# A change to a kernel

A Trainium2 kernel in Tile for eight cores. Each change is traced through the code before it is run; then its result is given, and at the end why.

## The kernel

This version passes the check below. Parts that the changes do not touch are left out, as marked.

~~~python
import contextlib
import numpy as np
import ml_dtypes
import concourse.bass as bass
from concourse import mybir
from concourse.libnrt import PhysicalAddress
from concourse.replica_groups import get_dma_mask_from_physical, logical_to_physical_core_id
BF = mybir.dt.bfloat16
F32 = mybir.dt.float32
ACT = mybir.ActivationFunctionType
ALU = mybir.AluOpType
NC8 = 8
ALL = [list(range(NC8))]
def input_shard_spec():
    return {}
def _tables():
    i = np.arange(128)
    ident = np.eye(128, dtype=np.float32)
    U = (i[:, None] > i[None, :]).astype(np.float32)
    V = (i[:, None] <= i[None, :]).astype(np.float32)
# ... lines 21 to 29 stand in the diff
    for r in range(NC8):
        core[r, :, 0] = float(r > 0)
        core[r, :, 1] = (jj < r)
        for k in range(NC8):
            core[r, k, 2:130] = ((jj < k) & (k < r))
    return cb, core
def kernel(tc, ins, outs):
    nc = tc.nc
    cb_np, core_np = _tables()
    cb_d = nc.inline_tensor(cb_np, name="k_cb")
    core_d = nc.inline_tensor(core_np, name="k_core")
    out = outs[0]
    x_d = ins["L0_attn_x"]
    pools = []
    def mkpool(**kw):
        p = tc.tile_pool(**kw)
        pools.append(p)
        return p.__enter__()
    cst = mkpool(name="cst", bufs=1)
    wk = mkpool(name="wk", bufs=1)
    act_pool = mkpool(name="actp", bufs=12)
    sg_pool = mkpool(name="sgp", bufs=3)
    ps = mkpool(name="ps", bufs=6, space=bass.MemoryType.PSUM)
    pa = mkpool(name="pa", bufs=1, space=bass.MemoryType.PSUM)
    dr = mkpool(name="dr", bufs=1, space=bass.MemoryType.DRAM)
    def psum(shape, dt=F32):
        return ps.tile(shape, dt, tag="b", name="psb")
    V = nc.vector
    S = nc.scalar
    G = nc.gpsimd
    T = nc.tensor
    def mm(o, l, r, start, stop):
        return T.matmul(o, l, r, start=start, stop=stop)
    SY = nc.sync
    BID = mybir.EngineType
    stack = contextlib.ExitStack()
    stack.enter_context(tc.manual_schedule(engines={BID.PE, BID.DVE, BID.Activation, BID.SP}))
    S.preload_act_table_set("natural_log_exp_and_others")
    cT = cst.tile([128, 2], BF, name="cT")
    S.dma_start(cT[:], ins["L0_c"][0, :].rearrange("(k p) -> p k", p=128))
    cw = cst.tile([128, 5, 4], BF, name="cw")
    S.dma_start(cw[:], ins["L0_attn_conv_w"][:, :].rearrange("(t p) k -> p t k", p=128))
    cbA = cst.tile([128, 192], BF, name="cbA")
    S.dma_start(cbA[:], cb_d[:, 0:192])
    ident = cbA[:, 0:128]
# ... lines 75 to 80 stand in the diff
    xt = wk.tile([128, 2, 256], BF, name="xt")
    SY.dma_start(xt[:], x_d[0, bass.ds(pid * 256, 256), :].rearrange("(t p) d -> p t d", p=128))
# ... lines 83 to 105 stand in the diff
    rw = cst.tile([128, 2, 64], BF, name="rw")
    SY.dma_start(rw[:], ins["L0_ffn_router_w"][:, :].rearrange("(p k) e -> p k e", k=2))
    swg = cst.tile([128, 2, 2, 256], BF, name="swg")
    SY.dma_start(swg[:], ins["L0_ffn_swg"][:, :, :].rearrange("s (p k) h -> p s k h", k=2))
    swu = cst.tile([128, 2, 2, 256], BF, name="swu")
# ... lines 111 to 124 stand in the diff
    for c in range(NCH):
        wgs.append(cst.tile([128, EC, 2, 64], BF, name=f"wg{c}"))
        wus.append(cst.tile([128, EC, 2, 64], BF, name=f"wu{c}"))
        wds.append(cst.tile([128, EC // 2, 256], BF, name=f"wd{c}"))
    def load_gu0(c):
        es = slice(c * EC, (c + 1) * EC)
        return [SY.dma_start(wgs[c][:], ins["L0_ffn_wg"][es, :, :].rearrange("e (p k) f -> p e k f", k=2))]
    def load_gu1(c):
        es = slice(c * EC, (c + 1) * EC)
        return [SY.dma_start(wus[c][:], ins["L0_ffn_wu"][es, :, :].rearrange("e (p k) f -> p e k f", k=2))]
    def load_gu(c):
        return load_gu0(c) + load_gu1(c)
    def load_d(c):
        es = slice(c * EC, (c + 1) * EC)
        return [SY.dma_start(wds[c][:], ins["L0_ffn_wd"][es, :, :].rearrange("(i a) f d -> (a f) i d", a=2))]
    acc = [pa.tile([128, 512], F32, name=f"acc{t}") for t in range(2)]
    warm = cst.tile([128, 512], BF, name="warm")
    V.memset(warm[:], 0.0)
# ... lines 143 to 154 stand in the diff
    V.reciprocal(csl[:, 2, :], csl[:, 1, :])
    cs = cst.tile([128, 2], BF, name="cs")
    V.tensor_mul(cs[:], csl[:, 2, :], cT[:])
    csb = cst.tile([128, 2, 128], BF, name="csb")
    md = cst.tile([128, 12], F32, name="md")
    mdp = cst.tile([128, 4], F32, name="mdp")
    def modmm(m, mps):
        sec = m // 2
        for k in range(2):
            if sec in (3, 4):
                l = wmod[:, k, sec * 256 + (m % 2):(sec + 1) * 256:2]
            else:
                l = wmod[:, k, m * 128:(m + 1) * 128]
            mm(mps[:, m:m + 1], l, cs[:, k:k + 1], k == 0, k == 1)
    dg = cst.tile([128, 4, 4, 128], BF, name="dg")
    dgx = cst.tile([128, 4, 192], BF, name="dgx")
    cwf = cst.tile([128, 5, 4], F32, name="cwf")
    def mkdg(eng, ft, k):
        o, i = (dg[:, ft, k, :], ident) if ft < 4 else (dgx[:, k, :], identx)
        if eng is S:
            S.mul(o, i, cwf[:, ft, k:k + 1])
        else:
            eng.tensor_scalar_mul(o, i, cwf[:, ft, k:k + 1])
    V.tensor_copy(cwf[:], cw[:])
    for k in range(4):
# ... lines 180 to 203 stand in the diff
    V.bn_aggr(ag1[:, 1, 0:2], st1[:, 1, :])
    V.bn_stats(st1[0:4, 2, :], xh[:])
    V.bn_aggr(ag1[0:4, 2, 0:2], st1[0:4, 2, :])
    S.activation(ag1[:, 0:2, 2], ag1[:, 0:2, 1], ACT.Ln, bias=epsb[:, 0:1])
    S.activation(ag1[:, 0:2, 3], ag1[:, 0:2, 2], ACT.Exp, scale=-0.5)
    S.activation(ag1[0:4, 2, 2:3], ag1[0:4, 2, 1:2], ACT.Ln, bias=epsb[0:4, 0:1])
    S.activation(ag1[0:4, 2, 3:4], ag1[0:4, 2, 2:3], ACT.Exp, scale=-0.5)
# ... lines 211 to 243 stand in the diff
        p = psum([128, 260])
        for kd in range(2):
            mm(p[:, 0:259], winT[:, kd, 512 + ft * 128:512 + (ft + 1) * 128], hT[:, kd, 1:260], kd == 0, kd == 1)
        up[ft] = p
    def uev(ft, eng):
        (S.copy if eng is S else V.tensor_copy)(ub[:, ft, 0:259], up[ft][:, 0:259])
# ... lines 250 to 280 stand in the diff
                mm(acc[t][:, ft * 128:(ft + 1) * 128], ub[:, ft, t * 128 + k:t * 128 + k + 128], dg[:, ft, k, :], False, k == 3 and ft == 3)
# ... lines 282 to 341 stand in the diff
        p = psum([128, 2, 256])
        for i in range(2):
            ft = i2 * 2 + i
# ... lines 345 to 361 stand in the diff
    mkxd(0, 0)
# ... lines 363 to 371 stand in the diff
            c = slice(hf * 256, hf * 256 + 256)
            mm(sp[:, c], Bs[:, t, :], xd[:, t, c], t == 1 and hf == 0, t == 0 and hf == 1)
    pBT = psum([64, 256], BF)
# ... lines 375 to 388 stand in the diff
        for d in ds:
            if len(stream) >= 3:
                gated(d, stream[-3].ins.name)
            if after is not None:
# ... lines 393 to 416 stand in the diff
    Gm = wk.tile([128, 384], BF, name="Gm")
# ... lines 418 to 433 stand in the diff
    M1 = wk.tile([128, 8, 128], BF, name="M1")
    sdo = wk.tile([128, 4, 256], BF, name="sdo")
    Cp = wk.tile([128, 4, 256], BF, name="Cp")
    for i2 in range(2):
        p = psum([128, 2, 256])
        for j in range(2):
            i = i2 * 2 + j
            for hh in range(2):
                q = slice(hh * 64, (hh + 1) * 64)
                h = 2 * i + hh
                mm(p[q, j, :], abf[:, 0, h:h + 1].to_broadcast([128, 64]), V1b, True, False)
                mm(p[q, j, 128:256], abf[:, 1, h:h + 1].to_broadcast([128, 64]), Vb, False, True)
        S.activation(sdo[:, i2 * 2:i2 * 2 + 2, :], p[:], ACT.Exp)
    for t in range(2):
        ts_ = slice(t * 128, (t + 1) * 128)
        G.tensor_mul(Cp[:, :, ts_], sdo[:, :, ts_], CT[:, ts_].unsqueeze(1).to_broadcast([128, 4, 128]))
    for hp in range(4):
        p = psum([128, 2, 256])
        for j in range(2):
            h = hp * 2 + j
            mm(p[:, j, :], aU[:, 0, h, :], V1b, True, False)
            mm(p[:, j, 128:256], abf[:, 1, h:h + 1].to_broadcast([128, 128]), Vb, False, True)
        S.activation(L0[:, hp * 2:hp * 2 + 2, :], p[:], ACT.Exp)
        if hp % 2:
            c = slice(hp * 2 - 2, hp * 2 + 2)
            V.tensor_mul(M0[:, c], L0[:, c], Gm[:, 0:256].unsqueeze(1).to_broadcast([128, 4, 256]))
    yps = [psum([128, 4, 128]) for _ in range(2)]
    sin_p = psum([128, 4, 64])
    sin = wk.tile([128, 4, 64], BF, name="sin")
    yf = wk.tile([128, 2, 4, 128], BF, name="yf")
    ysq = wk.tile([128, 2, 4, 128], BF, name="ysq")
    l1p = []
    for hq in range(2):
        p = psum([128, 4, 128])
        for j in range(4):
            mm(p[:, j, :], aU[:, 1, hq * 4 + j, :], Vb, True, True)
        S.activation(L1[:, hq * 4:hq * 4 + 4, :], p[:], ACT.Exp)
    for i in range(4):
# ... lines 472 to 478 stand in the diff
    woT = cst.tile([128, 4, 256], BF, name="woT")
    for t in range(2):
        for i in range(4):
            mm(yps[t][:, i, :], xD[:, t, i * 128:(i + 1) * 128], ident, i == 0, False)
    def ydiag(t, s_, m_):
        for i in range(4):
            for hh in range(2):
                h = i * 2 + hh
                mm(yps[t][hh * 64:(hh + 1) * 64, i, :], xdt[:, s_, h * 64:(h + 1) * 64], m_(h), False, False)
    def yoff(t):
        for i in range(4):
            for hh in range(2):
                q = slice(hh * 64, (hh + 1) * 64)
                mm(yps[t][q, i, :], sin[q, i, :], Cp[q, i, t * 128:(t + 1) * 128], False, i == 3)
    ydiag(0, 0, lambda h: M0[:, h, 0:128])
# ... lines 494 to 503 stand in the diff
            S.mul(woT[:, e2 * 2 + j, :], wop[e2][:, j, :], nwf[:, e2 * 2 + j:e2 * 2 + j + 1])
    for hq in range(2):
        c = slice(hq * 4, hq * 4 + 4)
        V.tensor_mul(M1[:, c], L1[:, c], Gm[:, 256:384].unsqueeze(1).to_broadcast([128, 4, 128]))
    V.tensor_mul(yf[:, 0], yps[0][:], sg[:, :, 0:128])
    V.tensor_mul(ysq[:, 0], yf[:, 0], yf[:, 0])
    ydiag(1, 0, lambda h: M0[:, h, 128:256])
    yoff_first = False
    ydiag(1, 1, lambda h: M1[:, h, :])
    yoff(1)
    V.tensor_mul(yf[:, 1], yps[1][:], sg[:, :, 128:256])
    V.tensor_mul(ysq[:, 1], yf[:, 1], yf[:, 1])
    z2 = wk.tile([128, 2, 256], BF, name="z2")
    rr = wk.tile([128, 2, 2], F32, name="rr")
    onec = onesb[:, 0:1]
    h2T = wk.tile([128, 2, 256], BF, name="h2T")
    st2 = wk.tile([128, 2, 6], F32, name="st2")
    ag2 = wk.tile([128, 2, 4], F32, name="ag2")
    x1 = wk.tile([128, 2, 256], F32, name="x1")
    op = [psum([128, 256]) for _ in range(2)]
    vps = [psum([128, 2]) for _ in range(2)]
    def vsum(t):
        for i in range(4):
            mm(vps[t][:, 0:1], ysq[:, t, i, :], onec, i == 0, i == 3)
    def oproj(t):
        for i in range(4):
            mm(op[t][:], yf[:, t, i, :], woT[:, i, :], i == 0, i == 3)
    def rstd(t):
        S.activation(rr[:, 0, t:t + 1], vps[t][:, 0:1], ACT.Ln, bias=epsb[:, 1:2], scale=1.0 / 512)
        S.activation(rr[:, 1, t:t + 1], rr[:, 0, t:t + 1], ACT.Exp, scale=-0.5)
    for t in range(2):
        oproj(t)
        vsum(t)
        rstd(t)
    for t in range(2):
        V.scalar_tensor_tensor(x1[:, t, :], op[t][:], rr[:, 1, t:t + 1], xt[:, t, :], ALU.mult, ALU.add)
        V.bn_stats(st2[:, t, :], x1[:, t, :])
        V.bn_aggr(ag2[:, t, 0:2], st2[:, t, :])
        S.activation(ag2[:, t, 2:3], ag2[:, t, 1:2], ACT.Ln, bias=epsb[:, 0:1])
        S.activation(ag2[:, t, 3:4], ag2[:, t, 2:3], ACT.Exp, scale=-0.5)
    V.tensor_copy(csb[:], cs[:].unsqueeze(2).to_broadcast([128, 2, 128]))
    for t in range(2):
        V.tensor_scalar(z2[:, t, :], x1[:, t, :], ag2[:, t, 0:1], ag2[:, t, 3:4], ALU.subtract, ALU.mult)
    dummy(5)
    h2p = [psum([128, 256], BF) for _ in range(2)]
    for t in range(2):
        for k in range(2):
            T.transpose(h2p[k][:, t * 128:(t + 1) * 128], z2[:, t, k::2], ident)
    V.tensor_scalar(h2T[:, 0, :], h2p[0][:], mdp[:, 2:3], md[:, 6:7], ALU.mult, ALU.add)
    h2ev = S.activation(h2T[:, 1, :], h2p[1][:], ACT.Identity, bias=md[:, 7:8], scale=mdp[:, 3:4])
    combT = wk.tile([64, 256], BF, name="combT")
    comb_d = dr.tile([64, 256], BF, name="comb_d")
    cbts = [wk.tile([128, 8, 256], BF, name=f"cbt{c}") for c in range(4)]
    lps = psum([128, 2, 64])
    for t in range(2):
        for k in range(2):
            mm(lps[:, t, :], h2T[:, k, t * 128:(t + 1) * 128], rw[:, k, :], k == 0, k == 1)
    NG = 18
    LAG = 8
    acts = {}
    pgu = {}
    def gu_mm(g):
        pg = psum([128, 2, 256])
        pu = psum([128, 2, 256])
        for (pp, sw, ws) in ((pg, swg, wgs), (pu, swu, wus)):
            for m in range(2):
                for k in range(2):
                    if g < 2:
                        l = sw[:, g, k, m * 128:(m + 1) * 128]
                        mm(pp[:, m, :], l, h2T[:, k, :], k == 0, k == 1)
                    else:
                        i = (g - 2) * 2 + m
                        c, r = divmod(i, EC // 2)
                        for a in range(2):
                            mm(pp[a * 64:(a + 1) * 64, m, :], ws[c][:, 2 * r + a, k, :], h2T[:, k, :], k == 0, k == 1)
        pgu[g] = (pg, pu)
    def gu_ew(g):
        pg, pu = pgu.pop(g)
        sgt = sg_pool.tile([128, 2, 256], BF, name="sgt")
        S.activation(sgt[:], pg[:], ACT.Silu)
# ... lines 584 to 586 left out
    def scale(g):
# ... lines 588 to 593 left out
    def down(g, ts):
        at = acts[g]
        for t in ts:
            for m in range(2):
                if g < 2:
                    r = swd[:, g * 2 + m, :]
# ... lines 600 to 603 left out
                mm(acc[t][:, 0:256], at[:, m, t * 128:(t + 1) * 128], r, g == 0 and m == 0, g == NG - 1 and m == 1)
# ... lines 605 to 608 left out
    for t in range(2):
        V.reduce_max(sm[t][:, 8:9], lps[:, t, :], axis=mybir.AxisListType.X)
        V.tensor_scalar_mul(sm[t][:, 9:10], sm[t][:, 8:9], -1.0)
    for t in range(2):
        S.activation(lb[t][:, 1, :], lps[:, t, :], ACT.Exp, bias=sm[t][:, 9:10])
    S.preload_act_table_set("silu_and_others")
    for t in range(2):
        V.tensor_add(lb[t][:, 0, :], lps[:, t, :], rb[:])
        V.max(sm[t][:, 0:8], lb[t][:, 0, :])
    for t in range(2):
        V.scalar_tensor_tensor(lb[t][:, 2, :], lb[t][:, 0, :], sm[t][:, 3:4], lb[t][:, 1, :], ALU.is_ge, ALU.mult, accum_out=sm[t][:, 10:11])
# ... lines 620 to 622 left out
    cps = psum([64, 256], BF)
    for t in range(2):
        T.transpose(cps[:, t * 128:(t + 1) * 128], cm[t][:], ident)
    V.tensor_copy(combT[:], cps[:])
    G.dma_start(comb_d[:], combT[:])
    cv = comb_d[:, :].rearrange("(i a) t -> a i t", a=2)
    for c in range(4):
        for a in range(2):
            G.dma_start(cbts[c][a * 64:(a + 1) * 64, :, :], cv[a, c * 8:(c + 1) * 8, :].unsqueeze(0).to_broadcast([64, 8, 256]))
    gu_ew(0)
    gu_ew(1)
    gb = cst.tile([128, 4, 256], F32, name="gb")
    gath = wk.tile([128, 2, 8, 256], BF, name="gath")
    for r in range(8):
        gated(G.memset(gath[:, :, r, :], 0.0), h2ev.ins.name)
    for b in range(1, NG // 2):
# ... lines 639 to 642 left out
        for g in dn:
            scale(g)
        if b == NG // 2 - 1:
            for g in range(NG - LAG, NG - LAG + 3):
                scale(g)
# ... lines 648 to 651 left out
        if b == 2:
            gps = psum([128, 256])
            for k in range(2):
                mm(gps[:], csb[:, k, :], wmod[:, k, 1280:1536], k == 0, k == 1)
            V.tensor_copy(gb[:, 3, :], gps[:])
        if b == 3:
            clampg(gb[:, 2, :], gb[:, 0, :], gb[:, 1, :], gb[:, 3, :])
    rest = range(NG - LAG, NG)
    for g in range(NG - LAG + 3, NG):
        scale(g)
# ... lines 662 to 664 left out
    def fin(t):
        V.tensor_mul(of[:, t, :], acc[t][:, 0:256], gb[:, 2, :])
# ... lines 667 to 673 left out
    with tc.collective(replica_groups=ALL, shared_outs=[gath[:]], sems=2) as c2:
        for t in range(2):
            s2 = c2.sems[t]
            for arm in tc.SwitchCoreId([mybir.EngineType.Pool], n=128):
# ... lines 678 to 687 left out
                else:
# ... lines 689 to 691 left out
                    c2.remote_dma(gath[:, t, r, :], o2[t][:], remote_sem=s2,
# ... lines 693 to 696 left out
    stack.close()
    for p in reversed(pools):
        p.__exit__(None, None, None)
~~~

## The check

Each version is built for the chip and then run in the instruction-level simulator with its race detector on. The run must end, and the outputs must be finite and agree with the reference within bounds. A version can fail by a data race, a semaphore race, a deadlock, NaN or inf, wrong values, a read of memory that it has not written, or a refusal by the build. The simulator fills memory that was never written with NaN and refuses most reads of bytes that still belong to an earlier tile. Tile gives a tile its slot at its first write; tiles of one tag take their slots in the order in which the code first writes them, while other ready work may be reordered; a deadlock over slots is found when the kernel is built.

## Change 1, to the kernel above

~~~diff
--- before.py
+++ after.py
@@ -21,9 +21,7 @@
     one = np.ones((128, 128), np.float32)
     dup = ident[:, 64:128]
     nhi = i % 16
-    m = np.arange(64)
-    dm = np.stack([(m[None, :] == (nhi * 4 + nlo)[:, None]) for nlo in range(4)], axis=1)
-    dm = dm.astype(np.float32).reshape(128, 256)
+    dm = (np.arange(16)[None, :] == nhi[:, None]).astype(np.float32)
     cb = np.concatenate([ident, dup, U, V, one, V, dm], axis=1).astype(ml_dtypes.bfloat16)
     core = np.zeros((NC8, 128, 130), np.float32)
     jj = i // 16
@@ -75,6 +73,7 @@
     identx = cbA[:, 0:192]
     wmod = cst.tile([128, 2, 1536], BF, name="wmod")
     wm_v = ins["L0_wmod"][:, :].rearrange("(k p) m -> p k m", p=128)
+    SY.dma_start(wmod[:, :, 0:512], wm_v[:, :, 0:512])
     win = cst.tile([128, 9, 256], BF, name="win")
     ipw = ins["L0_attn_in_proj_w"]
     pid = SY.partition_id()
@@ -83,23 +82,25 @@
     xh = wk.tile([4, 256], BF, name="xh")
     SY.dma_start(xh[:], x_d[0, bass.ds((pid * 256 + 2044) % 2048, 4), :])
     SY.dma_start(win[:, 4:9, :], ipw[512:1152, :].rearrange("(t p) d -> p t d", p=128))
-    SY.dma_start(wmod[:, :, 0:512], wm_v[:, :, 0:512])
+    wdtr = cst.tile([8, 256], BF, name="wdtr")
+    SY.dma_start(wdtr[:], ipw[1152:1160, :])
+    cbB = cst.tile([128, 528], BF, name="cbB")
+    SY.dma_start(cbB[:], cb_d[:, 192:720])
+    Ub = cbB[:, 0:128]
+    Vb = cbB[:, 128:256]
+    V1b = cbB[:, 128:384]
+    maskG = cbB[:, 128:512]
+    dm = cbB[:, 512:528]
+    onesb = cbB[:, 256:384]
+    SY.dma_start(win[:, 0:4, :], ipw[0:512, :].rearrange("(t p) d -> p t d", p=128))
     core = cst.tile([128, 130], F32, name="core")
     SY.dma_start(core[:], core_d[bass.ds(pid, 1), :, :].rearrange("a p c -> p (a c)"))
     flag = core[:, 0:1]
     valid = core[:, 1:2]
     sel = core[0:8, 2:130]
-    wdtr = cst.tile([8, 256], BF, name="wdtr")
-    SY.dma_start(wdtr[:], ipw[1152:1160, :])
-    cbB = cst.tile([128, 768], BF, name="cbB")
-    SY.dma_start(cbB[:], cb_d[:, 192:960])
-    Ub = cbB[:, 0:128]
-    Vb = cbB[:, 128:256]
-    V1b = cbB[:, 128:384]
-    maskG = cbB[:, 128:512]
-    dm = cbB[:, 512:768]
-    onesb = cbB[:, 256:384]
-    SY.dma_start(win[:, 0:4, :], ipw[0:512, :].rearrange("(t p) d -> p t d", p=128))
+    cbCb = cst.tile([128, 1], BF, name="cbCb")
+    for hh in range(2):
+        SY.dma_start(cbCb[hh * 64:(hh + 1) * 64, :], ins["L0_attn_conv_b"][576:640].unsqueeze(1))
     SY.dma_start(wmod[:, :, 512:1536], wm_v[:, :, 512:1536])
     wor = cst.tile([128, 2, 512], BF, name="wor")
     SY.dma_start(wor[:], ins["L0_attn_out_proj_w"][:, :].rearrange("(t p) e -> p t e", p=128))
@@ -111,14 +112,9 @@
     SY.dma_start(swu[:], ins["L0_ffn_swu"][:, :, :].rearrange("s (p k) h -> p s k h", k=2))
     hv = cst.tile([128, 3, 8], BF, name="hv")
     G.dma_start(hv[:, 1, :], ins["L0_attn_A_log"][:].partition_broadcast(128))
+    cbr = cst.tile([1, 640], BF, name="cbr")
+    G.dma_start(cbr[:], ins["L0_attn_conv_b"][:].unsqueeze(0))
     G.dma_start(hv[:, 0, :], ins["L0_attn_dt_bias"][:].partition_broadcast(128))
-    cbr = cst.tile([1, 704], BF, name="cbr")
-    G.dma_start(cbr[:, 0:640], ins["L0_attn_conv_b"][:].unsqueeze(0))
-    G.dma_start(hv[:, 2, :], ins["L0_attn_D"][:].partition_broadcast(128))
-    nwT = cst.tile([128, 4], BF, name="nwT")
-    G.dma_start(nwT[:], ins["L0_attn_norm_w"][:].rearrange("(t p) -> p t", p=128))
-    rb = cst.tile([128, 64], BF, name="rb")
-    G.dma_start(rb[:], ins["L0_ffn_router_bias"][:].partition_broadcast(128))
     NCH = 8
     EC = 64 // NCH
     wgs, wus, wds = [], [], []
@@ -143,12 +139,16 @@
     epsb = cst.tile([128, 2], F32, name="epsb")
     V.memset(epsb[:, 0:1], 1e-5)
     V.memset(epsb[:, 1:2], 1e-6)
+    onesf = cst.tile([128, 128], F32, name="onesf")
+    V.memset(onesf[:], 1.0)
+    lw = wk.tile([128, 8, 112], BF, name="lw")
+    V.memset(lw[:], 0.0)
     def dummy(n, cols=512):
         for _ in range(n):
             mm(acc[1][:, 0:cols], warm[:, 0:128], warm[:, 0:cols], True, True)
     def gated(d, name):
         tc.add_manual_dep(d.ins, name, mybir.DependencyInfo(mybir.DependencyClass.Sync, mybir.DependencyReason.DATA), reason="order")
-    dummy(10)
+    dummy(9)
     csl = cst.tile([128, 4, 2], F32, name="csl")
     S.activation(csl[:, 0, :], cT[:], ACT.Exp, scale=-1.0)
     V.tensor_scalar_add(csl[:, 1, :], csl[:, 0, :], 1.0)
@@ -180,24 +180,36 @@
         mkdg(V, 0, k)
     for k in range(4):
         mkdg(S, 1, k)
+    for ft in (2, 3):
+        for k in range(4):
+            mkdg(G, ft, k)
+    G.dma_start(hv[:, 2, :], ins["L0_attn_D"][:].partition_broadcast(128))
+    nwT = cst.tile([128, 4], BF, name="nwT")
+    G.dma_start(nwT[:], ins["L0_attn_norm_w"][:].rearrange("(t p) -> p t", p=128))
+    rb = cst.tile([128, 64], BF, name="rb")
+    G.dma_start(rb[:], ins["L0_ffn_router_bias"][:].partition_broadcast(128))
+    An = cst.tile([128, 8], F32, name="An")
+    S.activation(An[:], hv[:, 1, :], ACT.Exp)
     z = wk.tile([128, 2, 256], BF, name="z")
     zh = wk.tile([4, 256], BF, name="zh")
     st1 = wk.tile([128, 3, 6], F32, name="st1")
     ag1 = wk.tile([128, 3, 4], F32, name="ag1")
     winT = cst.tile([128, 2, 1160], BF, name="winT")
+    mps = psum([128, 12])
+    for m in range(4):
+        modmm(m, mps)
+    dummy(3)
     wtp = []
     for kd in range(2):
         p = psum([128, 640], BF)
         for j, t in enumerate(range(4, 9)):
             T.transpose(p[:, j * 128:(j + 1) * 128], win[:, t, kd * 128:(kd + 1) * 128], ident)
         wtp.append(p)
-    dummy(1)
     wdp = psum([128, 2, 8], BF)
     for kd in range(2):
         T.transpose(wdp[:, kd, :], wdtr[:, kd * 128:(kd + 1) * 128], ident[0:8, 0:8])
-    mps = psum([128, 12])
-    for m in range(4):
-        modmm(m, mps)
+    V.tensor_copy(md[:, 0:4], mps[:, 0:4])
+    V.tensor_scalar_add(mdp[:, 0:2], md[:, 2:4], 1.0)
     V.bn_stats(st1[:, 0, :], xt[:, 0, :])
     V.bn_stats(st1[:, 1, :], xt[:, 1, :])
     V.bn_aggr(ag1[:, 0, 0:2], st1[:, 0, :])
@@ -211,33 +223,28 @@
     for t in range(2):
         V.tensor_scalar(z[:, t, :], xt[:, t, :], ag1[:, t, 0:1], ag1[:, t, 3:4], ALU.subtract, ALU.mult)
     V.tensor_scalar(zh[:], xh[:], ag1[0:4, 2, 0:1], ag1[0:4, 2, 3:4], ALU.subtract, ALU.mult)
-    V.tensor_copy(md[:, 0:4], mps[:, 0:4])
-    V.tensor_scalar_add(mdp[:, 0:2], md[:, 2:4], 1.0)
     S.copy(winT[:, 0, 512:1152], wtp[0][:])
     V.tensor_copy(winT[:, :, 1152:1160], wdp[:])
     onesr = cbB[0:1, 256:384]
     hT = wk.tile([128, 2, 260], BF, name="hT")
     hp_ = [psum([128, 260], BF) for _ in range(2)]
     for t in range(2):
+        mm(acc[t][:], onesr, cbr[:, 0:512], True, False)
+    for t in range(2):
         for kd in range(2):
             T.transpose(hp_[kd][:, 4 + t * 128:4 + (t + 1) * 128], z[:, t, kd * 128:(kd + 1) * 128], ident)
     for kd in range(2):
         T.transpose(hp_[kd][:, 0:4], zh[:, kd * 128:(kd + 1) * 128], ident[0:4, 0:4])
-    for t in range(2):
-        mm(acc[t][:], onesr, cbr[:, 0:512], True, False)
     V.tensor_scalar(hT[:, 0, 0:260], hp_[0][:, 0:260], mdp[:, 0:1], md[:, 0:1], ALU.mult, ALU.add)
     S.activation(hT[:, 1, 0:260], hp_[1][:, 0:260], ACT.Identity, bias=md[:, 1:2], scale=mdp[:, 1:2])
     V.tensor_copy(winT[:, 1, 512:1152], wtp[1][:])
-    An = cst.tile([128, 8], F32, name="An")
-    S.activation(An[:], hv[:, 1, :], ACT.Exp)
-    for ft in (2, 3):
-        for k in (2, 3):
-            mkdg(G, ft, k)
-    G.tensor_copy(cbr[:, 640:704], cbr[:, 576:640])
+    Uf = cst.tile([128, 128], F32, name="Uf")
+    G.tensor_copy(Uf[:], Ub)
     dps = psum([128, 2, 8])
     for t in range(2):
         for kd in range(2):
-            mm(dps[:, t, :], hT[:, kd, 4 + t * 128:4 + (t + 1) * 128], winT[:, kd, 1152:1160], kd == 0, kd == 1)
+            mm(dps[:, t, :], hT[:, kd, 4 + t * 128:4 + (t + 1) * 128], winT[:, kd, 1152:1160], kd == 0, False)
+        mm(dps[:, t, :], onesr, hv[0:1, 0, :], False, True)
     ub = wk.tile([128, 5, 260], BF, name="ub")
     up = {}
     def umm(ft):
@@ -250,31 +257,23 @@
     for ft in range(5):
         umm(ft)
     dtw = wk.tile([128, 6, 2, 8], F32, name="dtw")
-    aE = wk.tile([128, 3, 8], F32, name="aE")
-    V.tensor_add(dtw[:, 0], dps[:], hv[:, 0, :].unsqueeze(1).to_broadcast([128, 2, 8]))
-    V.scalar_tensor_tensor(dtw[:, 1], dtw[:, 0], -1.0, dtw[:, 0], ALU.mult, ALU.min)
-    S.activation(dtw[:, 2], dtw[:, 1], ACT.Exp)
+    aE = wk.tile([128, 2, 8], F32, name="aE")
+    S.activation(dtw[:, 1], dps[:], ACT.Abs)
+    S.activation(dtw[:, 2], dtw[:, 1], ACT.Exp, scale=-1.0)
     S.activation(dtw[:, 3], dtw[:, 2], ACT.Ln, bias=1.0)
+    mkdg(V, 4, 0)
+    mkdg(V, 4, 1)
+    V.scalar_tensor_tensor(dtw[:, 4], dps[:], 0.0, dtw[:, 3], ALU.max, ALU.add)
+    V.scalar_tensor_tensor(aE[:, 1::-1, :], dtw[:, 4], -1.0, An[:].unsqueeze(1).to_broadcast([128, 2, 8]), ALU.mult, ALU.mult)
+    dt = dtw[:, 4]
+    abf = wk.tile([128, 2, 8], BF, name="abf")
+    V.tensor_copy(abf[:], aE[:, 1::-1, :])
     uev(0, S)
     uev(1, S)
-    mkdg(V, 2, 0)
-    mkdg(V, 2, 1)
-    V.scalar_tensor_tensor(dtw[:, 4], dtw[:, 0], 0.0, dtw[:, 3], ALU.max, ALU.add)
-    V.scalar_tensor_tensor(aE[:, 1::-1, :], dtw[:, 4], -1.0, An[:].unsqueeze(1).to_broadcast([128, 2, 8]), ALU.mult, ALU.mult)
-    dt = dtw[:, 4]
-    V.tensor_add(aE[:, 2, :], aE[:, 0, :], aE[:, 1, :])
-    aH = wk.tile([128, 2, 3, 8], BF, name="aH")
-    V.tensor_copy(aH[:, 0], aE[:])
-    V.tensor_sub(aH[:, 1], aE[:], aH[:, 0])
-    abf = aH[:, 0, 1::-1, :]
-    uev(2, S)
-    uev(3, S)
-    mkdg(V, 3, 0)
-    mkdg(V, 3, 1)
-    uev(4, V)
-    for k in range(4):
-        mkdg(V, 4, k)
-    G.tensor_scalar_mul(ub[:, :, 0:3], ub[:, :, 0:3], flag)
+    uev(2, V)
+    uev(3, V)
+    mkdg(V, 4, 2)
+    mkdg(V, 4, 3)
     def convx(t, fts):
         for ft in fts:
             for k in range(4):
@@ -282,60 +281,66 @@
     xs = wk.tile([128, 2, 512], BF, name="xs")
     xd = wk.tile([128, 2, 512], BF, name="xd")
     Bs = wk.tile([128, 2, 64], BF, name="Bs")
-    convx(1, (0, 1, 2, 3))
     eps_ = psum([128, 24])
-    for j in range(2):
-        aHf = aH[:, j].rearrange("p a h -> p (a h)")
-        mm(eps_[:, 0:16], Ub, aHf[:, 0:16], j == 0, False)
-        mm(eps_[:, 8:16], onesb, aHf[:, 0:8], False, False)
-        mm(eps_[:, 16:24], onesb, aHf[:, 16:24], False, j == 1)
+    aEf = aE[:].rearrange("p a h -> p (a h)")
+    mm(eps_[:, 0:16], Uf[:], aEf[:, 0:16], True, False)
+    mm(eps_[:, 8:16], onesf[:], aEf[:, 0:8], False, False)
+    mm(eps_[:, 16:24], onesf[:], aEf[:, 0:8], False, False)
+    mm(eps_[:, 16:24], onesf[:], aEf[:, 8:16], False, True)
     wE = wk.tile([128, 2, 2, 8], F32, name="wE")
     atot = wk.tile([1, 8], F32, name="atot")
     V.tensor_copy(atot[:], eps_[0:1, 16:24])
     S.activation(wE[:, 0], eps_[:, 0:16].rearrange("p (a h) -> p a h", a=2), ACT.Exp)
-    V.tensor_mul(wE[:, 1, 0], wE[:, 0, 1], dt[:, 0, :])
-    V.tensor_mul(wE[:, 1, 1], wE[:, 0, 0], dt[:, 1, :])
-    wgt = wE[:, 1]
     S.preload_act_table_set("silu_and_others")
-    aU = wk.tile([128, 2, 8, 128], BF, name="aU")
-    def mkaU(E, t):
-        E.tensor_mul(aU[:, t], Ub.unsqueeze(1).to_broadcast([128, 8, 128]), abf[:, t, :].unsqueeze(2).to_broadcast([128, 8, 128]))
-    mkaU(G, 0)
     recvA = wk.tile([8, 8], F32, name="recvA")
     with tc.collective(replica_groups=ALL, shared_outs=[recvA[:]], sems=1) as cc:
         (sA,) = cc.sems
         iA = cc.remote_dma_broadcast_einops(recvA[:], atot[:], remote_sem=sA, repeat="R p c -> S (R p) c")
         cc.wait_inc(sA, iA, acquire=[recvA[:]])
+    uev(4, V)
+    V.tensor_scalar_mul(ub[:, :, 0:3], ub[:, :, 0:3], flag)
+    V.tensor_mul(wE[:, 1, ::-1, :], wE[:, 0], dt[:, ::-1, :])
+    wgt = wE[:, 1]
+    aU = wk.tile([128, 2, 8, 128], BF, name="aU")
+    def mkaU(E, t):
+        E.tensor_mul(aU[:, t], Ub.unsqueeze(1).to_broadcast([128, 8, 128]), abf[:, t, :].unsqueeze(2).to_broadcast([128, 8, 128]))
+    mkaU(G, 0)
+    convx(1, (0, 1, 2, 3))
     pB = psum([128, 2, 64])
     for t in range(2):
         for k in range(4):
             mm(pB[:, t, :], ub[:, 4, t * 128 + k:t * 128 + k + 128], dgx[:, k, 0:64], k == 0, False)
         mm(pB[:, t, :], onesr, cbr[:, 512:576], False, True)
     convx(0, (0, 1, 2, 3))
-    mps2 = psum([128, 12])
-    for m in range(4, 10):
-        modmm(m, mps2)
     gate_p = []
     for kd in range(2):
         p = psum([128, 512], BF)
         for t in range(4):
             T.transpose(p[:, t * 128:(t + 1) * 128], win[:, t, kd * 128:(kd + 1) * 128], ident)
         gate_p.append(p)
+    def silux(t, hf):
+        c = slice(hf * 256, hf * 256 + 256)
+        S.activation(xs[:, t, c], acc[t][:, c], ACT.Silu)
+    def mkxd(t, hf):
+        c = slice(hf * 256, hf * 256 + 256)
+        V.tensor_mul(xd[:, t, c].rearrange("p (h q) -> p h q", h=4), xs[:, t, c].rearrange("p (h q) -> p h q", h=4),
+                     wgt[:, t, hf * 4:hf * 4 + 4].unsqueeze(2).to_broadcast([128, 4, 64]))
+    cbC = cst.tile([128, 1], F32, name="cbC")
+    V.tensor_copy(cbC[:], cbCb[:])
+    dmv = cst.tile([128, 16], BF, name="dmv")
+    V.tensor_scalar_mul(dmv[:], dm, valid)
+    silux(1, 0)
+    silux(1, 1)
+    mkxd(1, 0)
+    mkxd(1, 1)
     V.tensor_copy(winT[:, 0, 0:512], gate_p[0][:])
     V.tensor_copy(winT[:, 1, 0:512], gate_p[1][:])
-    V.tensor_copy(md[:, 4:10], mps2[:, 4:10])
-    V.tensor_scalar_add(mdp[:, 2:4], md[:, 8:10], 1.0)
-    ga = cst.tile([128, 3, 2], F32, name="ga")
-    def clampg(o, t0, t1, src):
-        V.tensor_scalar(t0, src, 0.0, 0.5, ALU.is_ge, ALU.subtract)
-        V.scalar_tensor_tensor(t1, src, -1.0, src, ALU.mult, ALU.max)
-        V.tensor_scalar(t1, t1, 0.25, 2.0, ALU.max, ALU.mult)
-        V.tensor_mul(o, t0, t1)
     pC = psum([128, 256])
-    mm(pC[:, 0:128], cbr[:, 576:704], onesr, True, False)
-    mm(pC[:, 128:256], cbr[:, 576:704], onesr, False, False)
     for k in range(4):
-        mm(pC[:], dgx[:, k, 64:192], ub[:, 4, k:k + 256], False, k == 3)
+        mm(pC[:], dgx[:, k, 64:192], ub[:, 4, k:k + 256], k == 0, k == 3)
+    mps2 = psum([128, 12])
+    for m in range(4, 10):
+        modmm(m, mps2)
     sg = wk.tile([128, 4, 256], BF, name="sg")
     sg_p = []
     for i2 in range(2):
@@ -345,17 +350,6 @@
             for kd in range(2):
                 mm(p[:, i, :], winT[:, kd, ft * 128:(ft + 1) * 128], hT[:, kd, 4:260], kd == 0, kd == 1)
         sg_p.append(p)
-    def silux(t, hf):
-        c = slice(hf * 256, hf * 256 + 256)
-        S.activation(xs[:, t, c], acc[t][:, c], ACT.Silu)
-    def mkxd(t, hf):
-        c = slice(hf * 256, hf * 256 + 256)
-        V.tensor_mul(xd[:, t, c].rearrange("p (h q) -> p h q", h=4), xs[:, t, c].rearrange("p (h q) -> p h q", h=4),
-                     wgt[:, t, hf * 4:hf * 4 + 4].unsqueeze(2).to_broadcast([128, 4, 64]))
-    silux(1, 0)
-    silux(1, 1)
-    mkxd(1, 0)
-    mkxd(1, 1)
     S.activation(Bs[:], pB[:], ACT.Silu)
     silux(0, 0)
     silux(0, 1)
@@ -363,9 +357,16 @@
     mkxd(0, 1)
     CT = wk.tile([128, 256], BF, name="CT")
     BT = wk.tile([64, 256], BF, name="BT")
-    S.activation(CT[:], pC[:], ACT.Silu)
+    S.activation(CT[:], pC[:], ACT.Silu, bias=cbC[:, 0:1])
     for i2 in range(2):
         S.activation(sg[:, i2 * 2:i2 * 2 + 2, :], sg_p[i2][:], ACT.Silu)
+    S.preload_act_table_set("natural_log_exp_and_others")
+    xdt = wk.tile([128, 2, 512], BF, name="xdt")
+    xD = wk.tile([128, 2, 512], BF, name="xD")
+    def mkx(o, t, w):
+        G.tensor_mul(o[:, t, :].rearrange("p (h q) -> p h q", h=8), xs[:, t, :].rearrange("p (h q) -> p h q", h=8),
+                     w.unsqueeze(2).to_broadcast([128, 8, 64]))
+    mkx(xdt, 1, dt[:, 1, :])
     sp = psum([64, 512])
     for t in (1, 0):
         for hf in range(2):
@@ -375,14 +376,12 @@
     for t in range(2):
         T.transpose(pBT[:, t * 128:(t + 1) * 128], Bs[:, t, :], ident)
     st_sb = wk.tile([64, 512], BF, name="st_sb")
-    V.tensor_copy(st_sb[:, 256:512], sp[:, 256:512])
-    ev = S.copy(st_sb[:, 0:256], sp[:, 0:256])
+    ev = V.tensor_copy(st_sb[:], sp[:])
     recvS = wk.tile([128, 4, 512], BF, name="recvS")
     with tc.collective(replica_groups=ALL, shared_outs=[recvS[:]], sems=1) as cc:
         (sS,) = cc.sems
-        iS = cc.remote_dma_broadcast_einops(recvS[:], st_sb[:], remote_sem=sS, repeat="R (a b) c -> S (R a) b c", sizes={"a": 16})
+        iS = cc.remote_dma_broadcast_einops(recvS[:], st_sb[:], remote_sem=sS, repeat="R (b a) c -> S (R a) b c", sizes={"a": 16})
         cc.wait_inc(sS, iS, acquire=[recvS[:]])
-    S.preload_act_table_set("natural_log_exp_and_others")
     swd = cst.tile([128, 4, 256], BF, name="swd")
     stream = []
     def push(ds, after=None):
@@ -393,24 +392,28 @@
                 gated(d, after.ins.name)
                 after = None
             stream.append(d)
-    push(load_gu(0))
-    push(load_gu0(1))
-    push([SY.dma_start(swd[:], ins["L0_ffn_swd"][:, :, :].rearrange("s (q p) d -> p (s q) d", p=128))], ev)
-    push(load_gu1(1))
+    push(load_gu0(0))
+    push(load_gu1(0), ev)
+    push(load_gu(1))
+    push([SY.dma_start(swd[:], ins["L0_ffn_swd"][:, :, :].rearrange("s (q p) d -> p (s q) d", p=128))])
     for c in range(2, NCH):
         push(load_gu(c))
         push(load_d(c - 2))
     for c in range(NCH - 2, NCH):
         push(load_d(c))
     V.tensor_copy(BT[:], pBT[:])
+    V.tensor_copy(md[:, 4:10], mps2[:, 4:10])
+    V.tensor_scalar_add(mdp[:, 2:4], md[:, 8:10], 1.0)
+    ga = cst.tile([128, 3, 2], F32, name="ga")
+    def clampg(o, t0, t1, src):
+        V.tensor_scalar(t0, src, 0.0, 0.5, ALU.is_ge, ALU.subtract)
+        V.scalar_tensor_tensor(t1, src, -1.0, src, ALU.mult, ALU.max)
+        V.tensor_scalar(t1, t1, 0.25, 2.0, ALU.max, ALU.mult)
+        V.tensor_mul(o, t0, t1)
     mkaU(V, 1)
-    xdt = wk.tile([128, 2, 512], BF, name="xdt")
-    xD = wk.tile([128, 2, 512], BF, name="xD")
-    for t in (1, 0):
-        G.tensor_mul(xD[:, t, :].rearrange("p (h q) -> p h q", h=8), xs[:, t, :].rearrange("p (h q) -> p h q", h=8),
-                     hv[:, 2, :].unsqueeze(2).to_broadcast([128, 8, 64]))
-        G.tensor_mul(xdt[:, t, :].rearrange("p (h q) -> p h q", h=8), xs[:, t, :].rearrange("p (h q) -> p h q", h=8),
-                     dt[:, t, :].unsqueeze(2).to_broadcast([128, 8, 64]))
+    mkx(xdt, 0, dt[:, 0, :])
+    mkx(xD, 0, hv[:, 2, :])
+    mkx(xD, 1, hv[:, 2, :])
     gp = psum([128, 384])
     mm(gp[:, 0:256], BT[:, 0:128], CT[0:64, :], True, True)
     mm(gp[:, 256:384], BT[:, 128:256], CT[0:64, 128:256], True, True)
@@ -418,16 +421,13 @@
     V.tensor_mul(Gm[:], gp[:], maskG)
     wps = psum([128, 8])
     mm(wps[:], sel, recvA[:], True, True)
-    wx = wk.tile([128, 2, 8], F32, name="wx")
-    S.activation(wx[:, 0, :], wps[:], ACT.Exp)
+    wx = wk.tile([128, 8], F32, name="wx")
+    S.activation(wx[:], wps[:], ACT.Exp)
     clampg(ga[:, 2, :], ga[:, 0, :], ga[:, 1, :], md[:, 4:6])
-    wos = cst.tile([128, 2, 512], BF, name="wos")
+    dga = cst.tile([128, 2, 128], BF, name="dga")
     for kh in range(2):
-        V.tensor_scalar_mul(wos[:, kh, :], wor[:, kh, :], ga[:, 2, kh:kh + 1])
-    V.tensor_scalar_mul(wx[:, 1, :], wx[:, 0, :], valid)
-    lw = wk.tile([128, 8, 256], BF, name="lw")
-    for h in range(8):
-        V.tensor_scalar_mul(lw[:, h, :], dm, wx[:, 1, h:h + 1])
+        V.tensor_scalar_mul(dga[:, kh, :], ident, ga[:, 2, kh:kh + 1])
+    V.tensor_mul(lw[:, :, 48:64], dmv[:].unsqueeze(1).to_broadcast([128, 8, 16]), wx[:].unsqueeze(2).to_broadcast([128, 8, 16]))
     L0 = wk.tile([128, 8, 256], BF, name="L0")
     L1 = wk.tile([128, 8, 128], BF, name="L1")
     M0 = wk.tile([128, 8, 256], BF, name="M0")
@@ -472,7 +472,7 @@
         for b in range(4):
             for hh in range(2):
                 h = 2 * i + hh
-                mm(sin_p[hh * 64:hh * 64 + 64, i, :], lw[:, h, b * 64:(b + 1) * 64], recvS[:, b, h * 64:(h + 1) * 64], b == 0, b == 3)
+                mm(sin_p[hh * 64:hh * 64 + 64, i, :], lw[:, h, 48 - b * 16:112 - b * 16], recvS[:, b, h * 64:(h + 1) * 64], b == 0, b == 3)
     V.tensor_copy(sin[:], sin_p[:])
     nwf = cst.tile([128, 4], F32, name="nwf")
     G.tensor_copy(nwf[:], nwT[:])
@@ -494,10 +494,10 @@
     yoff(0)
     wop = []
     for e2 in range(2):
-        p = psum([128, 2, 256], BF)
+        p = psum([128, 2, 256])
         for j in range(2):
             for kh in range(2):
-                T.transpose(p[:, j, kh * 128:(kh + 1) * 128], wos[:, kh, (e2 * 2 + j) * 128:(e2 * 2 + j + 1) * 128], ident)
+                mm(p[:, j, kh * 128:(kh + 1) * 128], wor[:, kh, (e2 * 2 + j) * 128:(e2 * 2 + j + 1) * 128], dga[:, kh, :], j == 0 and kh == 0, j == 1 and kh == 1)
         wop.append(p)
     for e2 in range(2):
         for j in range(2):
~~~

### Trace

1. Hunks in order.
   - `_tables`: `dm` shrinks to [128,16].
   - Loads: `wmod` first part, `wdtr`, `cbB` (528 columns), `core` and `cbCb` are new or moved. `cbr` is 640 wide.
   - `onesf` and `lw` memsets are added; dummy counts change.
   - `mkdg(G, 2/3, 0..3)`, `An` and the `mps` matmuls move earlier, with the `md` copy. The `acc` bias matmuls move.
   - `Uf` is added, and `dps` gets a bias matmul.
   - Softplus goes through `Abs`; `aE` has two rows; `abf` is a tile.
   - `eps_` uses fp32 operands, `wE` is reversed, and the collective on `recvA` moves earlier.
   - `pC` loses its bias matmuls; `mps2` moves later.
   - `st_sb` has one copy; `recvS` uses "(b a)"; the weight stream is reordered.
   - `dga` replaces `wos`, `lw` is 112 wide, and `wop` is F32.

2. Constant columns. `ident` 128 + `dup` 64 = 192; U, V, one, V give 512; `dm` adds 16, total 720. `cb_d[:, 192:720]` is 528 columns, equal to `cbB`. `dm = cbB[:, 512:528]` begins after the second V. The offsets agree.

3. Does `lw` still pick the right state row? `dm[i, j]` is 1 where j = i % 16. `lw[:, :, 48:64]` holds it times `wx`. The window is `48 - b*16 : 112 - b*16`.
   - b=0: 48:112, the block at positions 0..15.
   - b=1: 32:96, the block at 16..31.
   - b=3: 0:64, the block at 48..63.
   
   So the output row is b*16 + a, and "R (b a) c -> S (R a) b c" with a=16 puts source row b*16 + a at partition R*16 + a, slot b. Both sides changed together. Columns 0:48 and 64:112 come from `V.memset(lw[:], 0.0)`, so no NaN enters. `valid` is now in `dmv`, written before its use.

4. Is the new "(b a)" legal as a transfer? The Trainium skill (DMA page) warns that an SBUF-side pattern whose non-leading dim steps whole partitions mis-addresses. With order a, b, c, the source's b steps 16 partitions. With order b, a, c, the destination's a steps partitions in a later dim. The old "(a b)" merged into one source partition dim. If the page's rule held for this helper too, one descriptor pattern would be unsafe; four transfers, one per b, would each be plain 16-partition copies. The printed call, `remote_dma_broadcast_einops(..., sizes={"a": 16})`, does not show which of these the helper emits. This remains the main open point and proves no fault.

5. Softplus. `dps` starts at kd=0, continues at kd=1 with stop False, and ends with `mm(dps[:, t, :], onesr, hv[0:1, 0, :], False, True)`: K=1, N=8. The t=1 start clears bits only after t=0 is complete. `S.activation(dtw[:, 1], dps[:], ACT.Abs)`, then Exp with scale -1 and Ln with bias 1, give log(1+exp(-|x|)). The `max` term adds max(x,0), with one PSUM input. Abs sits in every table set as filler, as the Trainium skill states on its ScalarE page.

6. `aE[:, 1::-1, :]` puts t=1 in row 0 and t=0 in row 1. `abf` reverses again, so `abf[:, 0]` is t=0. In `eps_`:
   - columns 0:8 are U·a1;
   - 8:16 are U·a0 plus ones·a1;
   - 16:24 are ones·a1 plus ones·a0, the old sum.
   
   The first matmul has start True and clears the bank, so the first write at 16:24 overwrites and the second adds. Both operands are F32. For `wE[:, 1, ::-1, :]`, j=0 gives `wE[1,1] = wE[0,0]*dt[1]` and j=1 gives `wE[1,0] = wE[0,1]*dt[0]`, equal to the removed lines.

7. Does the six-slot `ps` tag close a cycle under program order? First writes are 1 `mps`, 2-3 `wtp`, 4 `wdp`, 5-6 `hp_`.
   - 7 `dps` can take the slot of `mps`: `V.tensor_copy(md[:, 0:4], ...)` is its last reader and needs only PE work already issued.
   - 8-12 are `up[0..4]`, filling six slots with `dps`.
   - 13 `eps_` can take the slot of `dps`: its last reader is the `max` line on V, which waits on S Ln and precedes `atot`. `uev(4, V)` comes later, but `eps_` does not need its slot.
   - 14 `pB`, 15-16 `gate_p`, 17 `pC` and 18 `mps2` reuse the `up` slots, all evacuated by S or V without waiting on these matmuls, or another free slot such as that of `eps_`.
   - 19-20 `sg_p` take the last slot left of `eps_` and the `up` tiles, then that of `pB`; `pB` is freed by `Bs`, behind only `silux(1, *)`.
   - 21 `sp` and 22 `pBT` take the `gate_p` slots; 23 `gp` takes `pC` after CT.
   - 24 `wps` can take a slot that the `st_sb` and `BT` copies free (those of `sp` and `pBT`); both copies stand on V before `Gm`, the reader of `gp`.
   
   No wait points backwards.

8. V waits at `mkxd(1, 0)` for `silux(1, 0)`, which needs `convx(1)`. That needs `dg`, `ub` and the flag multiply, all earlier on their engines. `dg` for 2 and 3 has all four k from Pool; `dgx` has k 0,1 and 2,3 from V before `pB`.

9. `acc`: `dummy(3)` precedes the bias matmuls, whose start True over 512 columns seeds `convx`. Nothing writes `acc[1]` between them and `silux`.

10. `pC` rows 0..63 and 64..127 both hold channels 576..639, since `dgx` columns 64:192 are identity's second half and its duplicate. `cbCb` loads `conv_b[576:640]` into both halves, and `cbC` feeds the Silu bias as F32 [128,1]. An HWDGE load cannot cast; the bf16 `cw` load from the ACT queue suggests bf16 inputs, though the dtype of `conv_b` itself is not printed.

11. `wop`: lhsT `wor[:, kh, cols]` against diagonal `dga[:, kh, :]` gives out[m,n] = wor[n,m]·ga[n], the transpose of the former `wos`. [128,2,256] F32 is 2048 bytes, one bank; one start clears it and the four blocks are disjoint.

12. The stream: `push(load_gu1(0), ev)` gates an SP load on the `st_sb` copy. Everything that copy needs was queued on SP before it, so there is no cycle. Space falls: `lw` 4096 to 1792 bytes, `wos` 2048 to `dga` 512, against `onesf` and `Uf` at 512 each.

13. Weighing: slots, accumulation flags and reindexing all close. The riskiest new access is the `recvS` exchange; its indices close against `lw[:, h, 48 - b * 16:112 - b * 16]`, while its lowering is unseen. The forecast is a pass, with refusal or mis-addressing at that call as the likeliest way to be wrong.

Verdict before the run: it passes the check (chance of passing: 70 in 100).

### Result

The version passed the check.

## Why change 1 passed

A near version read memory that it had not written, or went out of bounds:

~~~text
concourse.bass_interp.WorkerFailure: Worker process crashed during simulation: 1 (exit code 1), 2 (exit code 1), 3 (exit code 1), 4 (exit code 1), 5 (exit code 1), 6 (exit code 1), 7 (exit code 1), 8 (exit code 1)
Worker 1 raised RuntimeError: Attempt to read data for sbuf tensor winT_241 (id: 66) accessed memory that's uninitialized
(The other workers' errors are in this exception's `raised`, and on stderr.)
~~~

From that version to this one:

~~~diff
--- before.py
+++ after.py
@@ -319,19 +319,4 @@
             T.transpose(p[:, t * 128:(t + 1) * 128], win[:, t, kd * 128:(kd + 1) * 128], ident)
         gate_p.append(p)
-    pC = psum([128, 256])
-    for k in range(4):
-        mm(pC[:], dgx[:, k, 64:192], ub[:, 4, k:k + 256], k == 0, k == 3)
-    mps2 = psum([128, 12])
-    for m in range(4, 10):
-        modmm(m, mps2)
-    sg = wk.tile([128, 4, 256], BF, name="sg")
-    sg_p = []
-    for i2 in range(2):
-        p = psum([128, 2, 256])
-        for i in range(2):
-            ft = i2 * 2 + i
-            for kd in range(2):
-                mm(p[:, i, :], winT[:, kd, ft * 128:(ft + 1) * 128], hT[:, kd, 4:260], kd == 0, kd == 1)
-        sg_p.append(p)
     def silux(t, hf):
         c = slice(hf * 256, hf * 256 + 256)
@@ -351,4 +336,19 @@
     V.tensor_copy(winT[:, 0, 0:512], gate_p[0][:])
     V.tensor_copy(winT[:, 1, 0:512], gate_p[1][:])
+    pC = psum([128, 256])
+    for k in range(4):
+        mm(pC[:], dgx[:, k, 64:192], ub[:, 4, k:k + 256], k == 0, k == 3)
+    mps2 = psum([128, 12])
+    for m in range(4, 10):
+        modmm(m, mps2)
+    sg = wk.tile([128, 4, 256], BF, name="sg")
+    sg_p = []
+    for i2 in range(2):
+        p = psum([128, 2, 256])
+        for i in range(2):
+            ft = i2 * 2 + i
+            for kd in range(2):
+                mm(p[:, i, :], winT[:, kd, ft * 128:(ft + 1) * 128], hT[:, kd, 4:260], kd == 0, kd == 1)
+        sg_p.append(p)
     S.activation(Bs[:], pB[:], ACT.Silu)
     silux(0, 0)
~~~

The place that could most easily have broken is the gate projection's read of `winT[:, kd, ft * 128:(ft + 1) * 128]`, that is columns 0:512. Those columns are written only by `V.tensor_copy(winT[:, 0, 0:512], gate_p[0][:])` and `V.tensor_copy(winT[:, 1, 0:512], gate_p[1][:])`. Tile derives a read-after-write dependency from the access history, in the order in which the code is written. A matmul written above the copy therefore gets no edge to it and reads unwritten bytes.

The near version shows this. It placed `pC`, `mps2` and the `sg_p` matmuls directly after `gate_p.append(p)`, above `silux`, `mkxd` and both copies. The message names `winT_241` as uninitialized, and the moved `sg_p` loop is the only reader of columns 0:512 in the lines that differ.

In this version the two copies stand after `mkxd(1, 1)`, and `pC`, `mps2` and `sg_p` follow them, so every `winT` column is written first: 0:512 by these copies, 512:1152 from `wtp`, 1152:1160 from `wdp`. Deciding rule: a tile's writer must be traced before the reader that is to see its data. It is inferred from the check's statement and the message.

The `recvS` exchange also holds: the pass shows the simulator accepts "(b a)" with the matching `lw` window.

The trace in hindsight. The forecast was right, but no step tests the risk the near version exposes: that the `winT[:, :, 0:512]` copies precede the `sg_p` matmuls. Step 7 covers only slots there, and step 13 names `recvS` as riskiest.

Recounted and holding: 528 columns, windows 48:112, 32:96 and 0:64, `wop` at 2048 bytes, `lw` 4096 to 1792, `wos` 2048 to `dga` 512.

Step 7, "15-16 `gate_p`, 17 `pC` and 18 `mps2` reuse the `up` slots, all evacuated": with `pB` that is five tiles, and the five `up` slots are enough for them, though each takes whichever slot is free.

Two details are false, and neither bears on the result. Step 8 says that `convx(1)` needs the flag multiply, but with t=1 it reads `ub` from column 128 on, and the multiply changes only columns 0:3, which `convx(0)` reads. Step 9 says that nothing writes `acc[1]` between the bias matmuls and `silux`; `convx(1)` accumulates into it there, and only no other write does.

Step 4 rested on the unseen lowering of the einops helper. The pass settles it for the simulator; on a chip, not run. Step 10's doubt over the dtype of `conv_b` is settled as far as the build accepting the load.

To carry over. When matmuls and the copies that fill their operand are both moved, check for each column range of the operand that the writing line still stands above the first reading line.
